# A change to a kernel

A Trainium2 kernel in raw Bass. Each change is traced through the code before it is run; then its result is given, and at the end why.

## The inputs

The reference program's inputs, by name, type and shape:

~~~text
x: float32 [64, 32, 512]
itok_B_0_15: int32 [64]
itok_B_6_15: int32 [64]
itok_Bx16_0_63: int32 [64, 16]
itok_B_207_1644: int32 [64]
L0_cond_weights: float32 [16, 32, 32]
L1_cond_base_weight: float32 [512, 512]
L1_cond_base_bias: float32 [512]
L1_cond_lora_A_w: float32 [32, 16, 512]
L1_cond_lora_B_w: float32 [32, 512, 16]
L2_cond_Wq: float32 [4096, 512]
L2_cond_Wk: float32 [1024, 512]
L2_cond_Wv: float32 [1024, 512]
L2_cond_Wo: float32 [512, 4096]
L2_cond_q_norm_w: float32 [128]
L2_cond_k_norm_w: float32 [128]
L2_cond_k_cache: float32 [64, 32, 8, 128]
L2_cond_v_cache: float32 [64, 32, 8, 128]
L3_cond_weights: float32 [16, 32, 32]
~~~

## The kernel

This version passes the check below. Parts that the changes do not touch are left out, as marked.

~~~python
from contextlib import ExitStack
import concourse.bass as bass
import numpy as np
from concourse import mybir
F32 = mybir.dt.float32
F32R = mybir.dt.float32r
I32 = mybir.dt.int32
ALU = mybir.AluOpType
ACT = mybir.ActivationFunctionType
B, C, T = 64, 32, 512
D, HQ, HK = 128, 32, 8
REP = HQ // HK
PAGES, PSIZE, NPP = 64, 32, 16
L = NPP * PSIZE
RANK, LORAS = 16, 32
CONDS = 16
P = 128
BT = P // C
NT = B // BT
HC = T // P
KW = (NPP + 1) * PSIZE
HW = 4 * P
QKB = HQ // 4 + HK // 4
VB = HK // 4
UG = BT * HK
NU = B * HK
SPLIT_AT = 5
SPLIT_LAG = 4
FIRST_AT = {8: 0, 13: 1}
LAG = 3
ROT = 24
H2 = HQ // 2
WO_AT = {u: 3 if u in (2, 6, 10, 14) else 2 for u in (UG - 2, UG - 1, *range(20))}
# ... lines 34 to 37 left out
LATE_HI = {23: 0, 25: 1}
LATE_LO = {24: 0, 26: 1}
RESIDUAL = 22
WO_SPLIT = 8
SCALE = 1.0 / float(np.sqrt(D))
EPS = 1e-6
NEG = -1e30
TWO_PI = 2.0 * np.pi
# ... lines 46 to 48 left out
ROUND = 1.5 * 2.0 ** 23
PI_IN = float(np.nextafter(np.float32(np.pi), np.float32(0)))
def ge(eng, sem, val):
    if not isinstance(val, int) or val > 0:
        eng.wait_ge(sem, val)
def build(nc, x, cond_row, id_row, bt_row, idx_pages, seq_tok, seq_all, w0, w3, wb, bias,
# ... lines 55 to 57 left out
    with ctx:
        def sb(name, shape, dt=F32):
            return ctx.enter_context(nc.sbuf_tensor(name, shape, dt))
        def rounded(name, region_at, offset, n):
            return nc.alloc_sbuf_tensor_at(name, [P, n], F32R, offset=region_at + 4 * offset)
        def sem(name):
            return ctx.enter_context(nc.semaphore(name))
        qkT_d = nc.dram_tensor("qkT_d", (B, D, QKB, P), F32, kind="Internal").ap()
        v_d = nc.dram_tensor("v_d", (REP, NT * P, VB, D), F32, kind="Internal").ap()
        oT_d = nc.dram_tensor("oT_d", (NT, D, BT, T), F32, kind="Internal").ap()
        x2_d = nc.dram_tensor("x2_d", (NT, P, T), F32, kind="Internal").ap()
# ... lines 69 to 72 left out
        WSZ = H2 * T
        wo_hi, wo_lo = (rounded(f"wo_{part}", atA, i * WSZ, WSZ)[:, :] for i, part in enumerate(("hi", "lo")))
        wo_raw = regA[:, WSZ:2 * WSZ]
        KSZ, VSZ, OSZ = (NPP + 1) * HK * PSIZE, 4 * HK * D, VB * D
        KV = KSZ + VSZ + OSZ
# ... lines 78 to 88 left out
        def inK(n):
            at[0] += n
            assert at[0] <= 2 * KV
            return regK[:, at[0] - n:at[0]]
# ... lines 93 to 105 left out
        CSZ = 31 * T + 224
# ... lines 107 to 109 left out
        def inC(n):
            at[0] += n
            assert at[0] <= CSZ
            return regC[:, at[0] - n:at[0]]
        def parts(name, n):
            at[0] += n
            assert at[0] <= CSZ
            return rounded(name, atC, at[0] - n, n)[:, :]
# ... lines 118 to 158 left out
        mask = sb("mask", [P, KW])
# ... lines 160 to 165 left out
        HD = D // 2
# ... lines 167 to 182 left out
        S = ctx.enter_context(nc.psum_tensor("S", [P, 1024], F32))
        oP = ctx.enter_context(nc.psum_tensor("oP", [P, 2048], F32))
        bank2 = [ctx.enter_context(nc.psum_tensor(f"bank{i}", [P, 512], F32)) for i in range(6, 8)]
# ... lines 186 to 220 left out
        s_qhi, s_qp = sem("s_qhi"), sem("s_qp")
        s_mask, s_qk, s_mx, s_exp, s_ri, s_p = (sem(f"s_{x}") for x in ("mask", "qk", "mx", "exp", "ri", "p"))
        s_ta, s_tb, s_evA, s_evB = sem("s_ta"), sem("s_tb"), sem("s_evA"), sem("s_evB")
        s_pv, s_po = sem("s_pv"), sem("s_po")
# ... lines 225 to 232 left out
        LATE = 16 * 10
        KLOAD = 16 * (NPP + 1)
        block = ctx.enter_context(nc.Block())
        def tile(i, j):
            return i + j // 4, j % 4, i * 4 + j
        def slot_of(o, b):
            return o.rearrange("p (j r n) -> p j r n", j=4, n=P)[:, :, :, b * C:(b + 1) * C]
        @block.sync
        def _(sp):
            SP = [mybir.EngineType.SP]
# ... lines 243 to 245 left out
            def load_x(i, j):
                i, j, t = tile(i, j)
                sp.dma_start(x_sb[j], x[bass.ds(t, 1)].rearrange("a p n -> p (a n)")).then_inc(s_xin[j], 16)
            def load_b(i, j):
                i, j, t = tile(i, j)
                _, rows = nc.values_load_multi_w_load_instructions(
                    ids[0:1, bass.ds(t * BT, BT)], engines=SP, min_val=0, max_val=LORAS - 1)
                for b in range(BT):
                    sp.dma_start(b4[j][b * RANK:(b + 1) * RANK, :],
                                 lora_b[bass.ds(rows[b], 1)].rearrange("a r n -> r (a n)")).then_inc(s_bin[j], 16)
# ... lines 256 to 293 left out
            def load_pages(b, par, first=0, count=NPP):
                _, pages = nc.values_load_multi_w_load_instructions(
                    btab[0:1, bass.ds(b * NPP + first, count)], engines=SP, min_val=0, max_val=PAGES - 1)
                for n in range(count):
                    sp.dma_start(k_sb[par][:, first + n, :, :].rearrange("p h t -> p (h t)"),
                                 kT_cache[bass.ds(pages[n], 1)].rearrange("a p n -> p (a n)")).then_inc(s_k[par], 16)
            def load_own_k(b, par):
                sp.dma_start(k_sb[par][:, NPP, :, :].rearrange("p h t -> p (h t)"),
                             qkT_d[bass.ds(b, 1), :, HK:QKB, :].rearrange("a p e n -> p (a e n)")).then_inc(s_k[par], 16)
            def load_q(b, par):
                sp.dma_start(q_sb[par][:, :],
                             qkT_d[bass.ds(b, 1), :, 0:HK, :].rearrange("a p e n -> p (a e n)")).then_inc(s_q[par], 16)
            def load_own_v(b, par):
                for r in range(REP):
                    sp.dma_start(vo_sb[par][r * C:(r + 1) * C, :],
                                 v_d[r, bass.ds(b * C, C), :, :].rearrange("p j d -> p (j d)")).then_inc(s_vs[par], 16)
# ... lines 310 to 313 left out
            def store_qk(e, t):
                sp.wait_ge(s_qT, e * NT + t + 1)
                sp.dma_start(qkT_d[t * BT:(t + 1) * BT, :, bass.ds(e, 1), :].rearrange("b p a n -> p b (a n)"),
                             st_sb[t % 2].rearrange("p (b n) -> p b n", b=BT)).then_inc(s_qst[t % 2], 16)
# ... lines 318 to 344 left out
            def group(g, first, last):
                for k in range(BT):
                    b = g * BT + (k + 2)
                    if not (last and k >= 2):
                        sp.wait_ge(s_qp, g * (2 * BT) + 2 * (k + 1))
                        load_q(b, k % 2)
# ... lines 351 to 357 left out
                    if last and k == 2:
                        sp.wait_ge(s_klo, NU - HK)
                        sp.wait_ge(s_qp, (NU - HK) // 4)
                        sp.wait_ge(s_po, NU // 4 - 2)
                        sp.dma_start(wo3_raw, wo[1]).then_inc(s_wo_in, 16)
                    if k == 2 and not first:
                        sp.wait_ge(s_x2y, g)
                        sp.dma_start(x2_d[bass.ds(g - 1, 1)].rearrange("a p n -> p (a n)"), x2r).then_inc(s_x2yst, 16)
                    if k == 3:
                        ge(sp, s_x2yst, g * 16)
                        sp.dma_start(x2r, x2_d[bass.ds(g, 1)].rearrange("a p n -> p (a n)")).then_inc(s_x2r, 16)
            group(0, True, False)
            with sp.Fori(1, NT - 1) as g:
                group(g, False, False)
            group(NT - 1, False, True)
            sp.wait_ge(s_klo, NU)
            sp.wait_ge(s_qp, NU // 4)
            sp.wait_ge(s_po, NU // 4)
            sp.wait_ge(s_ostst, 16 * 3 * BT)
            def load_o(g, i):
                sp.dma_start(o3_raw[i], oT_d[bass.ds(g, 1)].rearrange("a p b n -> p (a b n)")).then_inc(s_o3[i], 16)
            def load_xy(g, i):
                sp.dma_start(xy[i], x2_d[bass.ds(g, 1)].rearrange("a p n -> p (a n)")).then_inc(s_xy[i], 16)
            def store_out(g, i):
                sp.wait_ge(s_out, g + 1)
                sp.dma_start(out[bass.ds(g, 1)].rearrange("a p n -> p (a n)"), xy[i]).then_inc(s_outst, 16)
# ... lines 384 to 393 left out
            def turn_over(g, i, ahead):
                if ahead:
                    sp.wait_ge(s_o3lo, g + 2)
                    load_o(g + 3, 1 - i)
                store_out(g, i)
                sp.wait_ge(s_outst, g * 16 + 16)
                load_xy(g + 2, i)
# ... lines 401 to 409 left out
        def _(pool):
            PL = [mybir.EngineType.Pool]
            pool.wait_ge(s_ids, 32)
            pool.wait_ge(s_la, 16)
            def pick(i, j):
                ge(pool, s_hmm, i * 4 - 3 + j)
                _, rows = nc.values_load_multi_w_load_instructions(
                    ids[0:1, bass.ds(i * 16 + 4 * j, BT)], engines=PL, min_val=0, max_val=LORAS - 1)
                for b in range(BT):
                    nc.gpsimd.tensor_copy(a4[j][:, :, b * RANK:(b + 1) * RANK],
                                          la_sb[:, bass.ds(rows[b], 1), :].rearrange("p a (c r) -> p (a c) r", c=HC))\
                        .then_inc(s_pick[j], 1)
# ... lines 422 to 429 left out
            def next_idx(b, k):
                nc.gpsimd.tensor_copy(idx[k][:], idx_all[:, bass.ds(b * 4, 4)]).then_inc(s_idx, 1)
            def gather_v(k, par, m):
                nc.gpsimd.indirect_dma_start(
                    out=v_sb[par][:, m, :], out_offset=None, in_=v_cache,
                    in_offset=bass.IndirectOffsetOnAxis(ap=idx[k][:, m:m + 1], axis=0)).then_inc(s_v[par], 16)
# ... lines 436 to 442 left out
            def add_halves(e, t):
                pool.wait_ge(s_rot, e * NT + t + 1)
                ge(pool, s_tq, e * NT + t - 3)
                qv = qr_sb[t % 4].rearrange("p (h d) -> p h d", h=4)
                for lo, hi in ((0, HD), (HD, 0)):
                    nc.gpsimd.tensor_tensor(qv[:, :, lo:lo + HD], t1_sb[t % 2][:, :, lo:lo + HD],
                                            t2_sb[t % 2][:, :, hi:hi + HD], ALU.add).then_inc(s_qr, 1)
# ... lines 450 to 454 left out
            def step(g, u):
                fixed = isinstance(g, int)
                k, m = (u - 10) // HK, (u - 10) % HK
                if m < 4 and not (fixed and not 2 <= g * BT + k + 2 < B):
                    if m == 0:
                        b = g * BT + (k + 2)
                        pool.wait_ge(s_idx, b + 1)
                        pool.wait_ge(s_po, g * (2 * BT) + 2 * (k + 1))
                        next_idx(b + 1, (k + 3) % 4)
                    gather_v((k + 2) % 4, k % 2, m)
# ... lines 465 to 475 left out
            for u in range(ROT, UG):
                step(NT - 1, u)
            pool.wait_ge(s_po, NU // 4)
            for i in range(2):
                nc.gpsimd.memset(bd3[i], 0.0).then_inc(s_zero3, 1)
        @block.scalar
        def _(act):
            def pick(dst, table, tile, done):
                _, cs = nc.values_load_multi_w_load_instructions(
                    cond[0:1, bass.ds(tile * BT, BT)], engines=[mybir.EngineType.Activation], min_val=0, max_val=CONDS - 1)
                for b in range(BT):
                    at = slice(b * C, (b + 1) * C)
                    nc.scalar.copy(dst[at, at], table[at, bass.ds(cs[b], 1), :].rearrange("p a d -> p (a d)")).then_inc(done, 1)
            def x1_turned(i, j):
                i, j, t = tile(i, j)
                act.wait_ge(s_tx1, t + 1)
                nc.scalar.copy(x1T_sb[j], bank[4]).then_inc(s_x1T, 1)
                act.wait_ge(s_x1T, t + 1)
                nc.scalar.copy(x1T_hi[j % 2], x1T_sb[j]).then_inc(s_x1hi, 1)
            def pick0(i, j):
                i, j, t = tile(i, j)
                pick(bd0[j], w0_sb, t, s_pick0[j])
            def x2_turned(i, j):
                i, j, t = tile(i, j)
                act.wait_ge(s_tx2, t + 1)
                nc.scalar.copy(x2T_hi[:, :, bass.ds(t * P, P)],
                               bank[6 + j % 2].rearrange("p (c n) -> p c n", c=HC)).then_inc(s_x2T, 1)
                act.dma_start(x2_d[bass.ds(t, 1)].rearrange("a p n -> p (a n)"), x2_sb[j]).then_inc(s_x2st[j], 16)
            def split_w(block, k, c):
                if c == 0:
                    act.wait_ge(s_w, 16 * block + 16)
                at = slice(c * T, (c + 1) * T)
                nc.scalar.copy(w_hi[k][:, at], w_raw[k][:, at]).then_inc(s_whi, 1)
            def round1a(i, first, last):
                for j in range(4):
                    if not (last and j == 3):
                        x1_turned(i, j + 1)
                    if not last:
                        pick0(i, j + 4)
                    if not (first and j == 0):
                        x2_turned(i, j - 1)
                    if last:
                        for c in range(2):
                            split_w(j // 2, j // 2, j % 2 * 2 + c)
# ... lines 520 to 537 left out
            for j in range(VB):
                for t in range(NT):
                    u = j * NT + t
                    act.wait_ge(s_vp, u + 1)
                    ge(act, s_vst[t % 2], 16 * (u // 2))
                    nc.scalar.copy(st_sb[t % 2], bank[t % 4]).then_inc(s_vc, 1)
                    if j == 1 and 0 <= t - SPLIT_AT < HC:
# ... lines 545 to 549 left out
            def squares(e, t):
                act.wait_ge(s_pj, e * NT + t + 1)
                for h in range(4):
                    last = nc.scalar.activation(sq_sb[:, h * D:(h + 1) * D], bank[t % 4][:, h * D:(h + 1) * D], ACT.Square,
                                                accum_out=ss[:, t % 4, h:h + 1])
                last.then_inc(s_ss, 1)
                act.wait_ge(s_ss, e * NT + t + 1)
                nc.scalar.activation(sd[:, t % 4, :], ss[:, t % 4, :], ACT.Sqrt, bias=epsc[:], scale=1.0 / D).then_inc(s_sd, 1)
            def evac(e, t):
                act.wait_ge(s_tq, e * NT + t + 1)
                ge(act, s_qst[t % 2], e * 128 + 16 * (t // 2))
                nc.scalar.copy(st_sb[t % 2].rearrange("p (b h s) -> p h b s", b=BT, h=4),
                               bank[4 + t % 2].rearrange("p (h b s) -> p h b s", h=4, b=BT)).then_inc(s_qT, 1)
            def ahead(e, t):
                return (e, t + LAG) if t + LAG < NT else (e + 1, t + LAG - NT)
# ... lines 565 to 569 left out
            def block_qk(e, k):
                for t in range(NT):
                    squares(*ahead(e, t))
                    evac(e, t)
                    if 0 <= t - SPLIT_AT < HC:
                        split_w(e + (VB + 1), 1 - k, t - SPLIT_AT)
# ... lines 576 to 579 left out
            def split_k(n, u, pair):
                b, h = u // HK % 2, u % HK
                if h == 0:
                    act.wait_ge(s_k[b], pair * KLOAD + KLOAD)
                ge(act, s_qk, n - 1)
                nc.scalar.copy(k_hi[u % 2].rearrange("p (s t) -> p s t", t=PSIZE), k_sb[b][:, :, h, :]).then_inc(s_khi, 1)
            def split_q(m, u, pair):
                b, h = u // HK % 2, u % HK
                if h == 0:
                    act.wait_ge(s_q[b], pair * 16 + 16)
                ge(act, s_qk, m * 4 - 4)
                nc.scalar.copy(q_hi[u // 4 % 2], q_sb[b][:, h * P:h * P + HW]).then_inc(s_qhi, 1)
            def exps(n, u):
                act.wait_ge(s_mx, n + 1)
                p = p_sb[u % 4]
                nc.scalar.activation(p, p, ACT.Exp, bias=nmx[:, u % 4:u % 4 + 1],
                                     scale=-1.0, accum_out=rs[:, u % 4:u % 4 + 1]).then_inc(s_exp, 1)
            def out_heads(g, u):
# ... lines 598 to 600 left out
                if q % 2 == 0 and b < 2:
                    ge(act, s_lolate, g * 2 + (b - 1))
                    nc.scalar.copy(o_raw[b].rearrange("p (j r s) -> p j r s", j=4, s=C), o_heads).then_inc(s_oraw, 1)
                elif q % 2 == 0:
                    ge(act, s_wo, g)
                    nc.scalar.copy(slot_of(oT_hi, b), o_heads).then_inc(s_ohi, 1)
                else:
                    ge(act, s_ostst, g * (16 * BT) + 16 * (q // 2))
                    nc.scalar.copy(o_st.rearrange("p (j r s) -> p j r s", j=4, s=C), o_heads).then_inc(s_ost, 1)
            def late_high(g, b):
                act.wait_ge(s_oraw, g * 2 + (b + 1))
                ge(act, s_wo, g)
                nc.scalar.copy(slot_of(oT_hi, b), o_raw[b].rearrange("p (j r s) -> p j r s", j=4, s=C)).then_inc(s_hilate, 1)
            def own_turned(g, u):
                act.wait_ge(s_tb, g * HK + u // 4)
                ge(act, s_po, g * HK + (u // 4 - 1))
                nc.scalar.copy(pTo_sb, pT[:, 0:P]).then_inc(s_evB, 1)
            def split_wo(half, h, raw):
                if h == 0:
                    act.wait_ge(s_wo_in, 16 * half + 16)
                at = slice(h * T, (h + 1) * T)
                nc.scalar.copy(wo_hi[:, at], raw[:, at]).then_inc(s_wohi, 1)
            def step(g, u):
                n = g * UG + u
                fixed = isinstance(n, int)
                if u % 4 == 0 and not (fixed and n == 0):
                    own_turned(g, u)
                if not (fixed and n + 1 >= NU):
                    exps(n + 1, u + 1)
                if not (fixed and n + 4 >= NU):
                    split_k(n + 4, u + 4, g * 2 + (u + 4) // (2 * HK))
                act.wait_ge(s_ta, n + 1)
                ge(act, s_pv, n - 1)
                nc.scalar.copy(pT_sb[u % 2], pT).then_inc(s_evA, 1)
                if u % 4 == 0 and not (fixed and n == 0):
                    out_heads(g, u)
                if u % 4 == 2 and not (fixed and n + 6 >= NU):
                    split_q(g * (UG // 4) + (u // 4 + 2), u + 6, g * 2 + (u + 6) // (2 * HK))
                if u in LATE_HI:
                    late_high(g, LATE_HI[u])
            for t in range(NT):
                if t + LAG < NT:
                    squares(QKB - 1, t + LAG)
                if t in FIRST_AT:
                    if FIRST_AT[t] == 0:
                        split_q(0, 0, 0)
                    split_k(FIRST_AT[t], FIRST_AT[t], 0)
                if t == NT - LAG:
                    nc.scalar.activation(warm[:, 1:2], warm[:, 0:1], ACT.Exp)
                if t == NT - 1:
                    exps(0, 0)
                    split_k(2, 2, 0)
                evac(QKB - 1, t)
            split_k(3, 3, 0)
            split_q(1, 4, 0)
            for u in range(ROT):
                step(0, u)
                if 0 <= u - WO_SPLIT < H2:
                    split_wo(0, u - WO_SPLIT, wo_raw)
            with act.Fori(0, NT - 1) as g:
                for u in range(ROT, UG):
                    step(g, u)
                for u in range(ROT):
                    step(g + 1, u)
            for u in range(ROT, UG):
                step(NT - 1, u)
            own_turned(NT - 1, UG)
            out_heads(NT - 1, UG)
            def high(g, i):
                act.wait_ge(s_o3[i], (g - i) * 8 + 16)
                ge(act, s_wo3, g - 1)
                nc.scalar.copy(o3_hi[i].rearrange("p (r b s) -> p b r s", b=BT, s=C),
                               o3_raw[i].rearrange("p (b r s) -> p b r s", b=BT, s=C)).then_inc(s_o3hi, 1)
                ge(act, s_l3, g - 1)
                pick(bd3[i], w3_sb, g, s_bd3[i])
            act.wait_ge(s_late, LATE)
            act.wait_ge(s_zero3, 2)
            high(0, 0)
            act.wait_ge(s_wo, NT)
            for h in range(H2):
                split_wo(1, h, wo3_raw)
            high(1, 1)
            with act.Fori(1, NT // 2) as gg:
                for i in range(2):
                    high(gg * 2 + i, i)
        @block.vector
        def _(dve):
            chain = [0]
            def link(ins):
                chain[0] += 1
                ins.then_inc(s_dve, 1)
                dve.wait_ge(s_dve, chain[0])
            def add0(i, j):
                i, j, t = tile(i, j)
                dve.wait_ge(s_mm0, t + 1)
                nc.vector.tensor_tensor(x1_sb[j], bank[j % 2], x_sb[j], ALU.add).then_inc(s_x1, 1)
            def x1_low(i, j):
                i, j, t = tile(i, j)
                dve.wait_ge(s_x1hi, t + 1)
                nc.vector.tensor_tensor(x1T_lo[j % 2], x1T_sb[j], x1T_hi[j % 2].bitcast(F32), ALU.subtract).then_inc(s_x1lo, 1)
            def own_rank(i, j):
                i, j, t = tile(i, j)
                dve.wait_ge(s_hmm, t + 1)
                nc.vector.tensor_tensor(hT[j][0:BT * RANK, :], bank[5][0:BT * RANK, 0:P], hmask, ALU.mult).then_inc(s_hT, 1)
            def add1(i, j):
                i, j, t = tile(i, j)
                dve.wait_ge(s_mm1, t + 1)
                ge(dve, s_x2st[j], i * 16)
                nc.vector.tensor_tensor(x2_sb[j], bank[2 + j % 2], x1_sb[j], ALU.add).then_inc(s_x2, 1)
            def x2_low(i, j):
                i, j, t = tile(i, j)
                at = bass.ds(t * P, P)
                dve.wait_ge(s_x2T, t + 1)
                nc.vector.tensor_tensor(x2T_lo[:, :, at], bank[6 + j % 2].rearrange("p (c n) -> p c n", c=HC),
                                        x2T_hi[:, :, at].bitcast(F32), ALU.subtract).then_inc(s_x2lo, 1)
            def split_w(block, k, c):
                dve.wait_ge(s_whi, block * HC + (c + 1))
                at = slice(c * T, (c + 1) * T)
                nc.vector.tensor_tensor(w_lo[k][:, at], w_raw[k][:, at], w_hi[k][:, at].bitcast(F32), ALU.subtract)\
                    .then_inc(s_wlo, 1)
            nc.vector.memset(warm[:], 0.0).then_inc(s_warm, 1)
            for j in range(4):
                nc.vector.memset(bd0[j], 0.0).then_inc(s_zero, 1)
                nc.vector.memset(hT[j][BT * RANK:BT * RANK + 1, :], 1.0).then_inc(s_ones, 1)
            def round1a(i, first, last):
                for j in range(4):
                    if not (last and j >= 2):
                        add0(i, j + 2)
                    own_rank(i, j)
                    if not (last and j == 3):
                        x1_low(i, j + 1)
                    if not (first and j == 0):
                        x2_low(i, j - 1)
                    if last:
                        for c in range(2):
                            split_w(j // 2, j // 2, j % 2 * 2 + c)
                    add1(i, j)
            for j in range(2):
                add0(0, j)
            x1_low(0, 0)
            for c in range(HC):
                dve.wait_ge(s_wbhi, c + 1)
                at = slice(c * T, (c + 1) * T)
                nc.vector.tensor_tensor(wb_lo[:, at], wb_sb[:, at], wb_hi[:, at].bitcast(F32), ALU.subtract).then_inc(s_wblo, 1)
            dve.wait_ge(s_const, 32)
            round1a(0, True, False)
            with dve.Fori(1, NT // 4 - 1) as i:
                round1a(i, False, False)
            round1a(NT // 4 - 1, False, True)
            x2_low(NT // 4 - 1, 3)
            dve.wait_ge(s_late, LATE)
            link(nc.vector.tensor_copy(pos[:], seqt[:]))
            link(nc.vector.tensor_scalar(pos[:], pos[:], rowc[:], None, ALU.add))
            a3 = ang.rearrange("p (t f) -> p t f", t=NT)
            link(nc.vector.tensor_tensor(a3, pos[:, :].unsqueeze(2).to_broadcast([P, NT, HD]),
                                         invf[:, :].unsqueeze(1).to_broadcast([P, NT, HD]), ALU.mult))
            for k, turn in ((0, 0.0), (1, 0.25)):
                link(nc.vector.tensor_scalar(red, ang, 1.0 / TWO_PI, turn, ALU.mult, ALU.add))
                link(nc.vector.tensor_scalar(turns, red, ROUND, None, ALU.add))
                link(nc.vector.tensor_scalar(turns, turns, ROUND, None, ALU.subtract))
                link(nc.vector.scalar_tensor_tensor(out=red, in0=turns, scalar=-C1, in1=ang, op0=ALU.mult, op1=ALU.add))
                link(nc.vector.scalar_tensor_tensor(out=red, in0=turns, scalar=-C2, in1=red, op0=ALU.mult, op1=ALU.add))
                link(nc.vector.scalar_tensor_tensor(out=red, in0=turns, scalar=-C3, in1=red, op0=ALU.mult, op1=ALU.add))
                link(nc.vector.tensor_scalar(red, red, turn * TWO_PI, PI_IN, ALU.add, ALU.min))
                nc.vector.tensor_scalar(trig[k], red, -PI_IN, None, ALU.max).then_inc(s_ang, 1)
                dve.wait_ge(s_ang, k + 1)
            for c in range(HC):
                split_w(VB, 0, c)
            nc.vector.memset(mask[:, L:KW], 0.0)
            nc.vector.tensor_copy(seqf[:], seqi)
            nc.vector.memset(idx_all[:, B * 4:], 0.0)
            nc.vector.tensor_scalar(idx_all[:, 0:B * 4], idxi, float(PSIZE), rowc[:], ALU.mult, ALU.add).then_inc(s_idx0, 1)
            dve.wait_ge(s_sin, 2)
            sin3, cos3 = (trig[k].rearrange("p (t f) -> p t f", t=NT) for k in range(2))
            for k in range(2):
                for half, sign in ((0, 1.0), (HD, -1.0)):
                    w = qn_sb[:, k, half:half + HD].unsqueeze(1).to_broadcast([P, NT, HD])
                    nc.vector.tensor_tensor(tabs[:, 2 * k, :, half:half + HD], cos3, w, ALU.mult)
                    last = nc.vector.scalar_tensor_tensor(out=tabs[:, 2 * k + 1, :, half:half + HD], in0=sin3, scalar=sign,
                                                          in1=w, op0=ALU.mult, op1=ALU.mult)
            link(last)
            nc.vector.memset(epsc[:], EPS).then_inc(s_tab, 1)
            def rotate(e, t, k):
                n = e * NT + t
                dve.wait_ge(s_sd, n + 1)
                nc.vector.reciprocal(rstd[:, t % 4, :], sd[:, t % 4, :]).then_inc(s_rstd, 1)
                ge(dve, s_qr, n * 2 - 2)
                dve.wait_ge(s_rstd, n + 1)
                for m, dst in ((0, t1_sb), (1, t2_sb)):
                    for h in range(4):
                        last = nc.vector.scalar_tensor_tensor(
                            out=dst[t % 2][:, h, :], in0=bank[t % 4][:, h * D:(h + 1) * D], scalar=rstd[:, t % 4, h:h + 1],
                            in1=tabs[:, 2 * k + m, t, :], op0=ALU.mult, op1=ALU.mult)
                last.then_inc(s_rot, 1)
            def block_qk(e, buf, table):
                for t in range(NT):
                    rotate(e, t, table)
                    if buf is None and t == NT - 4:
                        make_mask(0)
                        split_q(0, 0)
                        split_k(0, 0)
                    if 0 <= t - SPLIT_AT - SPLIT_LAG < HC and buf is not None:
                        split_w(e + (VB + 1), 1 - buf, t - SPLIT_AT - SPLIT_LAG)
            def make_mask(b):
                nc.vector.tensor_scalar(mask[:, 0:L], iota[:], seqf[:, bass.ds(b, 1)], NEG, ALU.is_ge, ALU.mult)\
                    .then_inc(s_mask, 1)
            def split_k(n, u):
                b, h = u // HK % 2, u % HK
                dve.wait_ge(s_khi, n + 1)
                lo, hi = (k[u % 2].rearrange("p (s t) -> p s t", t=PSIZE) for k in (k_lo, k_hi))
                nc.vector.tensor_tensor(lo, k_sb[b][:, :, h, :], hi.bitcast(F32), ALU.subtract).then_inc(s_klo, 1)
            def split_q(m, u):
                b, h, i = u // HK % 2, u % HK, u // 4 % 2
                dve.wait_ge(s_qhi, m + 1)
                nc.vector.tensor_tensor(q_lo[i], q_sb[b][:, h * P:h * P + HW], q_hi[i].bitcast(F32), ALU.subtract)\
                    .then_inc(s_qp, 1)
            def masked_max(n, u, b):
                if u % HK == 0:
                    dve.wait_ge(s_mask, b + 1)
                dve.wait_ge(s_qk, n + 1)
                nc.vector.memset(hold[:, u % 4:u % 4 + 1], 0.0)
                nc.vector.tensor_tensor_reduce(
                    out=p_sb[u % 4], in0=scores, in1=mask[:], scale=-SCALE, scalar=3e38,
                    op0=ALU.add, op1=ALU.min, accum_out=nmx[:, u % 4:u % 4 + 1]).then_inc(s_mx, 1)
            def inverse(n, u):
                dve.wait_ge(s_exp, n + 1)
                nc.vector.reciprocal(rinv[:, u % 4:u % 4 + 1], rs[:, u % 4:u % 4 + 1]).then_inc(s_ri, 1)
            def normalise(n, u):
                dve.wait_ge(s_ri, n + 1)
                p, j = p_sb[u % 4], u % 4
                nc.vector.tensor_scalar(po_sb[u // 4 % 2][:, j * C:(j + 1) * C], p[:, L:KW], rinv[:, j:j + 1], None, ALU.mult)
                nc.vector.tensor_scalar(p[:, 0:L], p[:, 0:L], rinv[:, j:j + 1], None, ALU.mult).then_inc(s_p, 1)
            def out_low(g, b):
                dve.wait_ge(s_ohi, g * 2 + (b - 1))
                nc.vector.tensor_tensor(slot_of(oT_lo, b), o_heads, slot_of(oT_hi, b).bitcast(F32), ALU.subtract)\
                    .then_inc(s_oev, 1)
            def late_low(g, b):
                dve.wait_ge(s_hilate, g * 2 + (b + 1))
                nc.vector.tensor_tensor(slot_of(oT_lo, b), o_raw[b].rearrange("p (j r s) -> p j r s", j=4, s=C),
                                        slot_of(oT_hi, b).bitcast(F32), ALU.subtract).then_inc(s_lolate, 1)
            def residual(g):
                dve.wait_ge(s_wo, g + 1)
                dve.wait_ge(s_x2r, g * 16 + 16)
                nc.vector.tensor_tensor(x2r, yP, x2r, ALU.add).then_inc(s_x2y, 1)
            def split_wo(half, h, lo, raw):
                dve.wait_ge(s_wohi, half * H2 + h + 1)
                at = slice(h * T, (h + 1) * T)
                nc.vector.tensor_tensor(lo[:, at], raw[:, at], wo_hi[:, at].bitcast(F32), ALU.subtract).then_inc(s_wolo, 1)
            def step(g, u, before):
                n = g * UG + u
                fixed = isinstance(n, int)
                if not (fixed and n + 3 >= NU):
                    split_k(n + 3, u + 3)
                if not (fixed and n + 2 >= NU):
                    masked_max(n + 2, u + 2, g * BT + (u + 2) // HK)
                if not (fixed and n + 1 >= NU):
                    inverse(n + 1, u + 1)
                    normalise(n + 1, u + 1)
                if u % HK == 5 and not (fixed and n + 3 >= NU):
                    make_mask(g * BT + (u // HK + 1))
                if u % 4 == 3 and not (fixed and n + 5 >= NU):
                    split_q(g * (UG // 4) + (u // 4 + 2), u + 5)
                if u % HK == 4 and u // HK >= 2:
                    out_low(g, u // HK)
                if u in LATE_LO:
                    late_low(g, LATE_LO[u])
                if before is not None and u == RESIDUAL:
                    residual(before)
            block_qk(0, 0, 0)
            with dve.Fori(0, HK // 2 - 1) as ee:
                block_qk(ee * 2 + 1, 1, 0)
                block_qk(ee * 2 + 2, 0, 0)
            block_qk(HK - 1, 1, 0)
            block_qk(HK, 0, 1)
            block_qk(HK + 1, None, 1)
            split_k(1, 1)
            masked_max(0, 0, 0)
            split_k(2, 2)
            masked_max(1, 1, 0)
            inverse(0, 0)
            normalise(0, 0)
            split_q(1, 4)
            for u in range(ROT):
                if u == 4:
                    for j in range(2):
                        dve.wait_ge(s_qst[j], 16 * QKB * NT // 2)
                step(0, u, None)
                if 0 <= u - WO_SPLIT < H2:
                    split_wo(0, u - WO_SPLIT, wo_lo, wo_raw)
            with dve.Fori(0, NT - 1) as g:
                for u in range(ROT, UG):
                    step(g, u, None)
                for u in range(ROT):
                    step(g + 1, u, g)
            for u in range(ROT, UG):
                step(NT - 1, u, None)
            def low(g, i):
                dve.wait_ge(s_o3hi, g + 1)
                nc.vector.tensor_tensor(o3_lo[i].rearrange("p (r b s) -> p b r s", b=BT, s=C),
                                        o3_raw[i].rearrange("p (b r s) -> p b r s", b=BT, s=C),
                                        o3_hi[i].rearrange("p (r b s) -> p b r s", b=BT, s=C).bitcast(F32), ALU.subtract)\
                    .then_inc(s_o3lo, 1)
            def residual3(g, i):
                dve.wait_ge(s_wo3, g + 1)
                dve.wait_ge(s_xy[i], (g - i) * 8 + 16)
                nc.vector.tensor_tensor(xy[i], bank[i], xy[i], ALU.add).then_inc(s_x3, 1)
            def finish(g, i):
                dve.wait_ge(s_l3, g + 1)
                nc.vector.tensor_tensor(xy[i], bank[2 + i], xy[i], ALU.add).then_inc(s_out, 1)
            low(0, 0)
            residual(NT - 1)
            for h in range(H2):
                split_wo(1, h, wo3_lo, wo3_raw)
            low(1, 1)
            residual3(0, 0)
            with dve.Fori(0, NT // 2 - 1) as gg:
                for i in range(2):
                    low(gg * 2 + (i + 2), i)
                    residual3(gg * 2 + (i + 1), 1 - i)
                    finish(gg * 2 + i, i)
            residual3(NT - 1, 1)
            for i in range(2):
                finish(NT - 2 + i, i)
        @block.tensor
        def _(pe):
            def transposes(dst, src):
                for c in range(4):
                    last = nc.tensor.transpose(dst[:, c * P:(c + 1) * P], src[:, c * P:(c + 1) * P], ident[:])
                return last
            def mix0(i, j):
                i, j, t = tile(i, j)
                pe.wait_ge(s_pick0[j], i * 4 + 4)
                pe.wait_ge(s_xin[j], i * 16 + 16)
                ge(pe, s_x1, t - 1)
                nc.tensor.matmul(bank[j % 2], bd0[j], x_sb[j], start=True, stop=True).then_inc(s_mm0, 1)
            def turn1(i, j):
                i, j, t = tile(i, j)
                pe.wait_ge(s_x1, t + 1)
                ge(pe, s_x1T, t)
                transposes(bank[4], x1_sb[j]).then_inc(s_tx1, 1)
            def base(i, j):
                i, j, t = tile(i, j)
                pe.wait_ge(s_x1T, t + 1)
                pe.wait_ge(s_pick[j], i * 4 + 4)
                ge(pe, s_hT, t)
                for c in range(HC):
                    last = nc.tensor.matmul(bank[5][0:BT * RANK, 0:P], a4[j][:, c, :],
                                            x1T_sb[j][:, c * P:(c + 1) * P], start=(c == 0), stop=(c == HC - 1))
                last.then_inc(s_hmm, 1)
                pe.wait_ge(s_x1lo, t + 1)
                for c in range(HC):
                    rows, cols = slice(c * P, (c + 1) * P), slice(c * T, (c + 1) * T)
                    for m, (a, w) in enumerate(((x1T_hi, wb_hi), (x1T_hi, wb_lo), (x1T_lo, wb_hi))):
                        nc.tensor.matmul(bank[2 + j % 2], a[j % 2][:, rows], w[:, cols], start=(c == 0 and m == 0), stop=False)
            def own_adapters(i, j):
                i, j, t = tile(i, j)
                pe.wait_ge(s_hT, t + 1)
                pe.wait_ge(s_bin[j], i * 64 + 64)
                nc.tensor.matmul(bank[2 + j % 2], hT[j][0:BT * RANK + 1, :], b4[j][0:BT * RANK + 1, :], start=False, stop=True)\
                    .then_inc(s_mm1, 1)
            def turn2(i, j):
                i, j, t = tile(i, j)
                pe.wait_ge(s_x2, t + 1)
                ge(pe, s_x2lo, t - 1)
                transposes(bank[6 + j % 2], x2_sb[j]).then_inc(s_tx2, 1)
            def round1a(i, first, last):
                for j in range(4):
                    if not (last and j >= 2):
                        mix0(i, j + 2)
                    if not (last and j == 3):
                        turn1(i, j + 1)
                    if first and j == 0:
                        pe.wait_ge(s_wblo, HC)
                        pe.wait_ge(s_bias, 64)
                    base(i, j)
                    if not (first and j == 0):
                        turn2(i, j - 1)
                    own_adapters(i, j)
            pe.wait_ge(s_ones, 4)
            mix0(0, 0)
            mix0(0, 1)
            pe.wait_ge(s_const, 32)
            turn1(0, 0)
            round1a(0, True, False)
            with pe.Fori(1, NT // 4 - 1) as i:
                round1a(i, False, False)
            round1a(NT // 4 - 1, False, True)
            turn2(NT // 4 - 1, 3)
            def project(t, k):
                for c in range(HC):
                    rows, cols = slice(t * P, (t + 1) * P), slice(c * T, (c + 1) * T)
                    for m, (a, w) in enumerate(((x2T_hi, w_hi), (x2T_hi, w_lo), (x2T_lo, w_hi))):
                        last = nc.tensor.matmul(bank[t % 4], a[:, c, rows], w[k][:, cols],
                                                start=(c == 0 and m == 0), stop=(c == HC - 1 and m == 2))
                return last
            for j in range(VB):
                pe.wait_ge(s_wlo, (j + 1) * HC)
                for t in range(NT):
                    if j == 0:
                        pe.wait_ge(s_x2lo, t + 1)
                    ge(pe, s_vc, j * NT + t - 3)
                    project(t, j).then_inc(s_vp, 1)
            def project_qk(e, t, k):
                if t == 0:
                    pe.wait_ge(s_wlo, e * HC + (VB + 1) * HC)
                ge(pe, s_rot, e * NT + t - 3)
                project(t, k).then_inc(s_pj, 1)
            def turn_qk(e, t):
                pe.wait_ge(s_qr, e * (2 * NT) + 2 * t + 2)
                ge(pe, s_qT, e * NT + t - 1)
                transposes(bank[4 + t % 2], qr_sb[t % 4]).then_inc(s_tq, 1)
            def block_qk(e, k, last):
                for t in range(NT):
                    if t + LAG < NT:
                        project_qk(e, t + LAG, k)
                    elif not last:
                        project_qk(e + 1, t + LAG - NT, 1 - k)
                    turn_qk(e, t)
                    if last and t == NT - LAG:
                        score(0, 0, 0)
            def score(n, u, m):
                pe.wait_ge(s_klo, n + 1)
                if u % 4 == 0:
                    pe.wait_ge(s_qp, m + 1)
                ge(pe, s_mx, n)
                head = slice(u % 4 * P, (u % 4 + 1) * P)
                halves = (slice(0, 9 * PSIZE), slice(9 * PSIZE, KW))
                for i, (q, k) in enumerate(((q_hi, k_hi), (q_hi, k_lo), (q_lo, k_hi))):
                    for at in halves:
                        last = nc.tensor.matmul(scores[:, at], q[u // 4 % 2][:, head], k[u % 2][:, at],
                                                start=(i == 0), stop=(i == 2))
                last.then_inc(s_qk, 1)
            def turn_p(g, u):
                n = g * UG + u
                pe.wait_ge(s_p, n + 1)
                if u % 4:
                    ge(pe, s_evA, n)
                else:
                    ge(pe, s_evB, g * HK + u // 4)
                transposes(pT, p_sb[u % 4]).then_inc(s_ta, 1)
            def turn_own(g, u):
                pe.wait_ge(s_evA, g * UG + u + 1)
                nc.tensor.transpose(pT[:, 0:P], po_sb[u // 4 % 2], ident[:]).then_inc(s_tb, 1)
            def values(g, u):
                n = g * UG + u
                b, j = u // HK % 2, u % 4
                if u % HK == 0:
                    pair = g * 2 + u // (2 * HK)
                    pe.wait_ge(s_v[b], pair * 64 + 64)
                    ge(pe, s_ost, g * BT + u // HK)
                elif j == 0 and u // HK < 2:
                    pe.wait_ge(s_oraw, g * 2 + (u // HK + 1))
                elif j == 0:
                    pe.wait_ge(s_oev, g * 2 + (u // HK - 1))
                pe.wait_ge(s_evA, n + 1)
                for m in range(4):
                    last = nc.tensor.matmul(oP[:, j * 512:j * 512 + P], v_sb[b][:, m, u % HK * D:(u % HK + 1) * D],
# ... lines 1058 to 1069 left out
            def split_product(dst, o, w, h, first, last):
                rows, cols = slice(h * P, (h + 1) * P), slice(h * T, (h + 1) * T)
                for m, (a, c) in enumerate(((0, 0), (0, 1), (1, 0))):
                    done = nc.tensor.matmul(dst, o[a][:, rows], w[c][:, cols], start=(first and m == 0), stop=(last and m == 2))
                return done
            def out_proj(g, first, count):
                if first == 0:
                    pe.wait_ge(s_lolate, g * 2 + 2)
                    pe.wait_ge(s_oev, g * 2 + 2)
                    pe.wait_ge(s_wolo, H2)
                for i in range(first, first + count):
                    h, (a, w) = i // 3, ((oT_hi, wo_hi), (oT_hi, wo_lo), (oT_lo, wo_hi))[i % 3]
                    last = nc.tensor.matmul(yP, a[:, h * P:(h + 1) * P], w[:, h * T:(h + 1) * T],
                                            start=(i == 0), stop=(i == 3 * H2 - 1))
                if first + count == 3 * H2:
                    last.then_inc(s_wo, 1)
            def step(g, u, before):
                n = g * UG + u
                fixed = isinstance(n, int)
                if not (fixed and n + 2 >= NU):
                    score(n + 2, u + 2, g * (UG // 4) + (u + 2) // 4)
                turn_p(g, u)
                of = g if u >= UG - 2 else before
                if u in WO_AT and of is not None:
                    out_proj(of, WO_FROM[u], WO_AT[u])
                if u > 0:
                    values(g, u - 1)
                elif not (fixed and n == 0):
                    values(g - 1, UG - 1)
                if u % 4 == 3:
# ... lines 1100 to 1121 left out
            def out_proj3(g, i, first):
                pe.wait_ge(s_o3lo, g + 1)
                ge(pe, s_x3, g - 1)
                for h in range(H2):
                    if first:
                        pe.wait_ge(s_wolo, H2 + h + 1)
                    last = split_product(bank[i], (o3_hi[i], o3_lo[i]), (wo_hi, wo3_lo), h, h == 0, h == H2 - 1)
                last.then_inc(s_wo3, 1)
            def mix3(g, i):
                pe.wait_ge(s_x3, g + 1)
                pe.wait_ge(s_bd3[i], (g - i) * 2 + BT)
                nc.tensor.matmul(bank[2 + i], bd3[i], xy[i], start=True, stop=True).then_inc(s_l3, 1)
# ... lines 1134 to 1141 left out
def kernel(x, itok_B_0_15, itok_B_6_15, itok_Bx16_0_63, itok_B_207_1644, L0_cond_weights, L1_cond_base_weight,
# ... lines 1143 to 1146 left out
    def blocks(w, n):
        return np.asarray(w).reshape(n, T, HC, P).transpose(0, 3, 2, 1)
# ... lines 1149 to 1152 left out
    arrays = {
# ... lines 1154 to 1160 left out
        "w0": np.tile(np.asarray(L0_cond_weights).transpose(1, 0, 2), (BT, 1, 1)),
        "w3": np.tile(np.asarray(L3_cond_weights).transpose(1, 0, 2), (BT, 1, 1)),
# ... lines 1163 to 1174 left out
        "iota_c": np.tile(np.arange(L, dtype=np.float32), (P, 1)),
        "row_c": (np.arange(P) % C).astype(np.float32).reshape(P, 1),
        "invf_c": np.tile((1.0 / 10000.0 ** (np.arange(0, D, 2) / D)).astype(np.float32), (P, 1)),
# ... lines 1178 to 1181 left out
    aps = {k: nc.dram_tensor(k, v.shape, mybir.dt.from_np(v.dtype), kind="ExternalInput").ap() for k, v in arrays.items()}
    aps["out"] = nc.dram_tensor("out", (NT, P, T), F32, kind="ExternalOutput").ap()
# ... lines 1184 to 1187 left out
~~~

## The check

Each version is built for the chip and then run in the instruction-level simulator with its race detector on. The run must end, and the outputs must be finite and agree with the reference within bounds. A version can fail by a data race, a semaphore race, a deadlock, NaN or inf, wrong values, a read of memory that it has not written, or a refusal by the build. The simulator fills memory that was never written with NaN and refuses most reads of bytes that still belong to an earlier tile. The race detector takes semaphore waits and drains, with what follows from them, as order. Queue order serves between TensorE's matmuls and transposes, except in the row-tile case below; on another engine it does not order a compute instruction's write after an earlier compute instruction's read, whatever the distance. It also counts as data races, when nothing orders them, two engines on one PSUM bank and 32-partition quadrant, reads included; two matmuls from different row tiles of one tiling mode into one bank and quadrant; and two Pool instructions in which different Q7 cores both read or both write the same 16 partitions, the cores being counted from each operand's start partition. A wait on an engine's compute instruction covers its earlier compute instructions. Most reads of SBUF or PSUM bytes last written under another tensor's name are refused, padding included.

## Change 1, to the kernel above

~~~diff
--- before.py
+++ after.py
@@ -802,6 +802,7 @@
                     if 0 <= t - SPLIT_AT - SPLIT_LAG < HC and buf is not None:
                         split_w(e + (VB + 1), 1 - buf, t - SPLIT_AT - SPLIT_LAG)
             def make_mask(b):
+                ge(dve, s_mx, b * HK)
                 nc.vector.tensor_scalar(mask[:, 0:L], iota[:], seqf[:, bass.ds(b, 1)], NEG, ALU.is_ge, ALU.mult)\
                     .then_inc(s_mask, 1)
             def split_k(n, u):
@@ -851,10 +852,11 @@
                 fixed = isinstance(n, int)
                 if not (fixed and n + 3 >= NU):
                     split_k(n + 3, u + 3)
+                if not (fixed and n + 1 >= NU):
+                    inverse(n + 1, u + 1)
                 if not (fixed and n + 2 >= NU):
                     masked_max(n + 2, u + 2, g * BT + (u + 2) // HK)
                 if not (fixed and n + 1 >= NU):
-                    inverse(n + 1, u + 1)
                     normalise(n + 1, u + 1)
                 if u % HK == 5 and not (fixed and n + 3 >= NU):
                     make_mask(g * BT + (u // HK + 1))
~~~

### Trace

1. The diff, hunk by hunk.
 - `make_mask(b)` gains `ge(dve, s_mx, b * HK)`. It touches `s_mx`, `mask` and the Vector queue.
 - In the Vector `step`, `inverse(n + 1, u + 1)` moves from behind `masked_max(n + 2, ...)` to in front of it. It touches `rs`, `rinv`, `s_exp` and `s_ri`; its guard `n + 1 >= NU` is kept.

2. Can the new wait be met? `masked_max(n)` brings `s_mx` to n+1. In `step`, `make_mask(g*BT + u//HK + 1)` runs at u%8 == 5.
 - First, g=0 u=5: b=1, value 8. The same step has already issued `masked_max(7)`, giving 8.
 - Middle, g=7 u=29: b=32, value 256. `masked_max(7*32+31=255)` gives 256.
 - Last, g=15 u=21: b=63, value 504. `masked_max(503)` gives 504. At u=29, n+3 = 512, so the call is skipped.
 - `make_mask(0)` in `block_qk` has integer 0, for which `ge` emits nothing.
 Every value is supplied by an instruction already ahead on the queue. Within `Fori` the value is an expression of g, the same kind that `dve.wait_ge(s_qk, n + 1)` takes.

3. Does the move close a cycle? Vector step n now waits `s_exp >= n+2` before it issues `masked_max(n+2)`. `exps(n+1)` is in Scalar step n and waits `s_mx >= n+2`, met by `masked_max(n+1)` of Vector step n-1.
 - Ahead of it, Scalar step n-1 has `split_k(n+3)` waiting `s_qk >= n+2`. That is `score(n+1)`, which needs `s_mx >= n+1` and `s_klo >= n+2`.
 - Scalar step n-1 also waits `s_ta >= n`, which is `turn_p(n-1)`, needing `s_p >= n` from `normalise(n-1)` in Vector step n-2.
 - `own_turned` needs `s_tb` from PE step n-1. Nothing printed there requires `masked_max(n+2)`.
 - `out_proj` at PE u=30 needs `s_oev` and `s_lolate`, raised by Vector steps 20, 24, 26 and 28.
 Parts of `out_heads` and `values` are left out. The printed waits there name `s_lolate` of the preceding group, `s_wo`, `s_ostst`, `s_v`, `s_ost`, `s_oraw`, `s_oev` and `s_evA`, none of which asks for `masked_max(n+2)`.

4. The ends of the loop. At step 0, `inverse(1)` needs `s_exp` 2. `exps(1)` needs `s_mx` 2, and both `masked_max(0)` and `masked_max(1)` precede the loop. The Scalar queue reaches it after `split_k(3,3)`, which `split_k(3)` on Vector already requires. At n=510, `inverse(511)` runs and `masked_max` is skipped; at n=511 both are skipped. No count goes missing.

5. What did the old position order? Before, `normalise` waited for `s_ri >= n+2` from an inverse queued behind `masked_max(n+2)`, so that wait covered the mask read. `make_mask` then overwrote `mask[:, 0:L]` safely. Now `s_ri` covers only `masked_max(n+1)`. Is the write over `mask` exposed to the read by `masked_max(n+2)`? With n+2 = 8b-1, `s_mx >= 8b` is exactly that read's completion, so the added wait carries the order. The Trainium skill's VectorE page warns that the DRAIN is no visibility fence for a same-engine read-after-write, so this semaphore matters rather than the queue.

6. Other accesses that leaned on the old `s_ri` coverage.
 - `p_sb[(n+2)%4]`, `nmx` and `hold` are next touched by `exps(n+2)` after `s_mx >= n+3`, or by `masked_max(n+6)` after its `s_qk` wait. The score behind that wait has itself waited on `s_mx`.
 - `scores` is overwritten by `score(n+3)` after `s_mx >= n+3`, so the two S banks keep their separation.
 - `split_q`, `out_low`, `late_low` and `residual` touch none of these buffers.

7. The moved inverse itself. It writes `rinv[(u+1)%4]`, last read by `normalise(n-3)`. `s_exp >= n+2` follows Scalar's earlier `s_ta >= n`, which follows `s_p >= n`; that covers `normalise(n-3)`. It reads `rs`, written by `exps(n+1)` and covered by the same `s_exp`. `exps(n+5)` rewrites that slot after `s_mx >= n+6`, behind this inverse. `normalise(n+1)` still waits `s_ri >= n+2`.

8. `masked_max(n+2)` overwrites `p_sb[(n+2)%4]`, read by `turn_p(n-2)` and `normalise(n-2)`. Its `s_qk >= n+3` wait names `score(n+2)`, queued after `turn_p(n-1)`, so both are covered. `s_mx` has one incrementing engine and no clear in the printed lines.

9. Weighing. Arithmetic is unchanged, and no operand or space is new. The riskiest access is the `mask` overwrite after `masked_max(n+2)`, closed by `ge(dve, s_mx, b * HK)`. The forecast is a pass, with small doubt left for the omitted lines.

Verdict before the run: it passes the check (chance of passing: 95 in 100).

### Result

The version passed the check. It also gave the right result on a Trainium2 chip.

## Why change 1 passed

A near version failed with a data race:

~~~text
RaceCondition: Single-core race (core 0)
WRITE(mask) without proper synchronization with prior op READ(mask) which is DVE instruction #1668, but this WRITE is only synchronized with DVE instructions through #1666.
Prior Instruction I-10403 : DVE TENSOR_TENSOR_REDUCE_ADD_MIN out=[dt.float32@regC_set+9344:[[16096, 128], [1, 544]], dt.float32@nmx_set+3:[[4, 128], [1, 1]]] in=[dt.float32@S_set+224:[[1024, 128], [1, 544]], dt.float32@mask_set:[[544, 128], [1, 544]], 300000000000000000000000000000000000000, -0.08838834764831843] isa_opcode=174 verify=True op_name=TENSOR_TENSOR_REDUCE_ADD_MIN rd1_en=True subdim=0 shape=CustomDveShape.TTSS imm2=0.0 row=1 perf_max=0 stateful=False 
[cut]
~~~

From that version to this one:

~~~diff
--- before.py
+++ after.py
@@ -803,4 +803,5 @@
                         split_w(e + (VB + 1), 1 - buf, t - SPLIT_AT - SPLIT_LAG)
             def make_mask(b):
+                ge(dve, s_mx, b * HK)
                 nc.vector.tensor_scalar(mask[:, 0:L], iota[:], seqf[:, bass.ds(b, 1)], NEG, ALU.is_ge, ALU.mult)\
                     .then_inc(s_mask, 1)
~~~

The new order puts `inverse(n + 1, u + 1)` ahead of `masked_max(n + 2, ...)`. The wait `dve.wait_ge(s_ri, n + 1)` in `normalise` therefore no longer covers the newest reader of `mask`, and `make_mask` writes `mask[:, 0:L]` right afterwards. Before the change the inverse stood behind that reader, so `s_ri` covered it.

The near version shows the gap. Its prior read is a TENSOR_TENSOR_REDUCE with output `nmx_set+3`, DVE #1668. The write is ordered only through #1666, likely the moved reciprocal, with the `hold` memset between them. Slot 3 fits the call `masked_max(n + 2, ...)` at u = 5, 13, 21 or 29, where u + 2 leaves remainder 3 modulo 4. The message does not name the unit.

The only differing line is `ge(dve, s_mx, b * HK)`. `masked_max(8b - 1)` brings `s_mx` to 8b, so for b = 1 the wait for 8 is met by `masked_max(7)`, the read at issue. It is always already queued, so the wait cannot hang.

The deciding rule, that Vector queue order does not order a write after an earlier read, is the stated rule of the check, and the message applies it. The other buffers stay ordered through `s_mx`, `s_qk`, `s_exp` and `s_p`.

The trace in hindsight. The forecast was right. Step 5 decided it: it found that `s_ri` now covers only `masked_max(n+1)` and that the added wait names the exposed read, which the near version's message confirms.

The recounted values hold: 8, 256 and 504 in step 2, and in step 3 `s_qk >= n+2` for `split_k(n+3)` and `s_ta >= n` in Scalar step n-1.

Step 3 rested partly on left-out lines of `out_heads`, `values` and the PE `step`, where `turn_own` is issued. The pass in the simulator settles that doubt about a cycle there, and the run on the chip gave the right result. Step 5 cites the DRAIN warning for read-after-write; the hazard here is write-after-read, for which the check's rule is what decides.

To carry over. When an instruction whose semaphore is waited on moves ahead of another on the Vector queue, list the reads its completion used to cover, and check that each later overwrite of those bytes has a wait that covers the last such read, or an explicit drain, ahead of it.
